# Retuning the front phase: where token gates live (SBUF or PSUM) and when the edge-scan chunks run

A Trainium2 kernel in raw Bass, reviewed for correctness before it was run.

## The reference

~~~python
import numpy as np
import jax
import jax.numpy as jnp
def _softmax(x, axis=-1):
    return jax.nn.softmax(x, axis=axis)
def _gelu(x):
    return jax.nn.gelu(x, approximate=True)
def _silu(x):
    return jax.nn.silu(x)
def _sigmoid(x):
    return jax.nn.sigmoid(x)
def _layernorm(x, axis=-1, eps=1e-05):
    m = jnp.mean(x, axis=axis, keepdims=True)
    v = jnp.var(x, axis=axis, keepdims=True)
    return (x - m) / jnp.sqrt(v + eps)
def _scatter_add(tgt, idx, src, axis=0):
    return tgt.at[idx].add(src)
def _segment_sum(src, seg, n):
    return jax.ops.segment_sum(src, seg, n)
kernel_name = 'mk_vit_tower_cls_d1_tok_img256_r4_2c8682'
def setup_inputs(seed: int=0):
    np.random.seed(seed)
    _w = jnp.asarray
    def _rec_inputs():
        import jax
        import jax.numpy as jnp
        _rk = jax.random.key(seed)
        x = -0.000202321 + 1.00025 * jax.random.normal(jax.random.fold_in(_rk, 1), (16, 64, 56, 56), jnp.float32)
        cls_tok = 0.02 * jax.random.normal(jax.random.fold_in(_rk, 5), (1, 1, 64), jnp.float32)
        return (x, cls_tok)
    x, cls_tok = _rec_inputs()
    def _L0_tok_setup():
        import jax, jax.numpy as jnp
        import numpy as np
        B, C, H, W = (8, 64, 56, 56)
        K = 3
        def _unfold3x3(x):
            b, c, h, w = x.shape
            xp = jnp.pad(x, ((0, 0), (0, 0), (1, 1), (1, 1)))
            patches = jnp.stack([xp[:, :, i:i + h, j:j + w] for i in range(K) for j in range(K)], axis=2)
            return patches.reshape(b, c * K * K, h * w).transpose(0, 2, 1)
        key = jax.random.key(seed)
        ks = jax.random.split(key, 8)
        d = C * K * K
        s1 = 1.0 / np.sqrt(d)
        s2 = 1.0 / np.sqrt(C)
        return {'x': jax.random.normal(ks[0], (B, C, H, W), jnp.float32), 'W1': jax.random.uniform(ks[1], (d, C), jnp.float32, -s1, s1), 'b1': jax.random.uniform(ks[2], (C,), jnp.float32, -s1, s1), 'W2': jax.random.uniform(ks[3], (C, d), jnp.float32, -s2, s2), 'b2': jax.random.uniform(ks[4], (d,), jnp.float32, -s2, s2), 'W3': jax.random.uniform(ks[5], (d, C), jnp.float32, -s1, s1), 'b3': jax.random.uniform(ks[6], (C,), jnp.float32, -s1, s1)}
    _L0_tok_all = _L0_tok_setup()
    _L0_tok_in = {k: v for k, v in _L0_tok_all.items() if k in ('W1', 'b1', 'W2', 'b2', 'W3', 'b3')}
    del _L0_tok_all
    def _L0_attn_setup():
        import jax, jax.numpy as jnp
        import numpy as np
        P = 64
        H = 64
        L = 1024
        BATCH = 4
        A_MAX = 1.0
        def _binary_op(q_i, q_j):
            A_i, b_i = q_i
            A_j, b_j = q_j
            iA, iB, iC, iD = jnp.split(A_i, 4, axis=-1)
            jA, jB, jC, jD = jnp.split(A_j, 4, axis=-1)
            A_new = jnp.concatenate([jA * iA + jB * iC, jA * iB + jB * iD, jC * iA + jD * iC, jC * iB + jD * iD], axis=-1)
            b1, b2 = jnp.split(b_i, 2, axis=-1)
            b_new = jnp.concatenate([jA * b1 + jB * b2, jC * b1 + jD * b2], axis=-1)
            return (A_new, b_new + b_j)
        key = jax.random.key(seed)
        k_u, k_a, k_b, k_c, k_d, k_dt = jax.random.split(key, 6)
        inv_sqrt_h = 1.0 / np.sqrt(H)
        inv_sqrt_p = 1.0 / np.sqrt(P)
        return {'input_sequence': jax.random.normal(k_u, (BATCH, L, H), dtype=jnp.float32), 'A_diag': jax.random.uniform(k_a, (P,), dtype=jnp.float32) * A_MAX, 'B': jax.random.uniform(k_b, (P, H, 2), minval=-inv_sqrt_h, maxval=inv_sqrt_h, dtype=jnp.float32), 'C': jax.random.uniform(k_c, (H, P, 2), minval=-inv_sqrt_p, maxval=inv_sqrt_p, dtype=jnp.float32), 'D': jax.random.normal(k_d, (H,), dtype=jnp.float32), 'dt': jax.random.normal(k_dt, (P,), dtype=jnp.float32) * 0.5}
    _L0_attn_all = _L0_attn_setup()
    _L0_attn_in = {k: v for k, v in _L0_attn_all.items() if k in ('A_diag', 'B', 'C', 'D', 'dt')}
    del _L0_attn_all
    def _L0_ffn_setup():
        import jax, jax.numpy as jnp
        import numpy as np
        B, N, D = (16, 1024, 64)
        NUM_EXPERTS, TOP_K, HEADS = (4, 2, 4)
        N_EDGES = 262144
        LN_EPS = 1e-05
        def _layernorm(x, g, b):
            mu = x.mean(-1, keepdims=True)
            var = ((x - mu) ** 2).mean(-1, keepdims=True)
            return (x - mu) * jax.lax.rsqrt(var + LN_EPS) * g + b
        def _forward(x, edge_index, W_gat, att_src, att_dst, b_gat, ln_gamma, ln_beta, W1, b1, W2, b2):
            Bc, Nc, Dc = x.shape
            M = Bc * Nc
            x_flat = x.reshape(M, Dc)
            h = (x_flat @ W_gat).reshape(M, HEADS, NUM_EXPERTS)
            loops = jnp.arange(M, dtype=edge_index.dtype)
            src = jnp.concatenate([edge_index[0], loops])
            dst = jnp.concatenate([edge_index[1], loops])
            a_src = (h * att_src).sum(-1)
            a_dst = (h * att_dst).sum(-1)
            e = jax.nn.leaky_relu(a_src[src] + a_dst[dst], negative_slope=0.2)
            e_max = jax.ops.segment_max(e, dst, num_segments=M)
            ee = jnp.exp(e - e_max[dst])
            denom = jax.ops.segment_sum(ee, dst, num_segments=M)
            alpha = ee / (denom[dst] + 1e-16)
            msg = h[src] * alpha[:, :, None]
            agg = jax.ops.segment_sum(msg, dst, num_segments=M).reshape(M, HEADS * NUM_EXPERTS) + b_gat
            scores = _layernorm(agg, ln_gamma, ln_beta).reshape(M, HEADS, NUM_EXPERTS).mean(1)
            scores = scores.reshape(Bc, Nc, NUM_EXPERTS)
            topk_s, topk_i = jax.lax.top_k(scores, TOP_K)
            w = jax.nn.softmax(topk_s, axis=-1)
            out = jnp.zeros_like(x)
            for ei in range(NUM_EXPERTS):
                g = jnp.where(topk_i == ei, w, 0.0).sum(-1)
                hh = jax.nn.gelu(x @ W1[ei] + b1[ei], approximate=False)
                out = out + g[..., None] * (hh @ W2[ei] + b2[ei])
            return out
        key = jax.random.key(seed)
        ks = jax.random.split(key, 8)
        s = 0.05
        return {'x': jax.random.normal(ks[0], (B, N, D), jnp.float32), 'W_gat': jax.random.normal(ks[1], (D, HEADS * NUM_EXPERTS), jnp.float32) * s, 'att_src': jax.random.normal(ks[2], (HEADS, NUM_EXPERTS), jnp.float32) * s, 'att_dst': jax.random.normal(ks[3], (HEADS, NUM_EXPERTS), jnp.float32) * s, 'b_gat': jnp.zeros((HEADS * NUM_EXPERTS,), jnp.float32), 'ln_gamma': jnp.ones((HEADS * NUM_EXPERTS,), jnp.float32), 'ln_beta': jnp.zeros((HEADS * NUM_EXPERTS,), jnp.float32), 'W1': jax.random.normal(ks[4], (NUM_EXPERTS, D, 2 * D), jnp.float32) * s, 'b1': jnp.zeros((NUM_EXPERTS, 2 * D), jnp.float32), 'W2': jax.random.normal(ks[5], (NUM_EXPERTS, 2 * D, D), jnp.float32) * s, 'b2': jnp.zeros((NUM_EXPERTS, D), jnp.float32), 'edge_index': jax.random.randint(ks[6], (2, N_EDGES), 0, B * N, jnp.int32)}
    _L0_ffn_all = _L0_ffn_setup()
    _L0_ffn_in = {k: v for k, v in _L0_ffn_all.items() if k in ('W_gat', 'att_src', 'att_dst', 'b_gat', 'ln_gamma', 'ln_beta', 'W1', 'b1', 'W2', 'b2', 'edge_index')}
    del _L0_ffn_all
    return {'x': x, 'cls_tok': cls_tok, 'L0_tok_W1': _L0_tok_in['W1'], 'L0_tok_b1': _L0_tok_in['b1'], 'L0_tok_W2': _L0_tok_in['W2'], 'L0_tok_b2': _L0_tok_in['b2'], 'L0_tok_W3': _L0_tok_in['W3'], 'L0_tok_b3': _L0_tok_in['b3'], 'L0_attn_A_diag': _L0_attn_in['A_diag'], 'L0_attn_B': _L0_attn_in['B'], 'L0_attn_C': _L0_attn_in['C'], 'L0_attn_D': _L0_attn_in['D'], 'L0_attn_dt': _L0_attn_in['dt'], 'L0_ffn_W_gat': _L0_ffn_in['W_gat'], 'L0_ffn_att_src': _L0_ffn_in['att_src'], 'L0_ffn_att_dst': _L0_ffn_in['att_dst'], 'L0_ffn_b_gat': _L0_ffn_in['b_gat'], 'L0_ffn_ln_gamma': _L0_ffn_in['ln_gamma'], 'L0_ffn_ln_beta': _L0_ffn_in['ln_beta'], 'L0_ffn_W1': _L0_ffn_in['W1'], 'L0_ffn_b1': _L0_ffn_in['b1'], 'L0_ffn_W2': _L0_ffn_in['W2'], 'L0_ffn_b2': _L0_ffn_in['b2'], 'L0_ffn_edge_index': _L0_ffn_in['edge_index']}
def reference(x, cls_tok, L0_tok_W1, L0_tok_b1, L0_tok_W2, L0_tok_b2, L0_tok_W3, L0_tok_b3, L0_attn_A_diag, L0_attn_B, L0_attn_C, L0_attn_D, L0_attn_dt, L0_ffn_W_gat, L0_ffn_att_src, L0_ffn_att_dst, L0_ffn_b_gat, L0_ffn_ln_gamma, L0_ffn_ln_beta, L0_ffn_W1, L0_ffn_b1, L0_ffn_W2, L0_ffn_b2, L0_ffn_edge_index):
    import jax
    import jax.numpy as jnp
    def _L0_tok_ref(x, W1, b1, W2, b2, W3, b3):
        import jax, jax.numpy as jnp
        import numpy as np
        B, C, H, W = (8, 64, 56, 56)
        K = 3
        def _unfold3x3(x):
            b, c, h, w = x.shape
            xp = jnp.pad(x, ((0, 0), (0, 0), (1, 1), (1, 1)))
            patches = jnp.stack([xp[:, :, i:i + h, j:j + w] for i in range(K) for j in range(K)], axis=2)
            return patches.reshape(b, c * K * K, h * w).transpose(0, 2, 1)
        t = _unfold3x3(x)
        h1 = jax.nn.relu(jnp.einsum('bld,dc->blc', t, W1) + b1)
        s = jax.nn.sigmoid(jnp.einsum('blc,cd->bld', h1, W2) + b2)
        out = jnp.einsum('bld,dc->blc', t * s, W3) + b3
        return out
    def _L0_attn_ref(input_sequence, A_diag, B, C, D, dt):
        import jax, jax.numpy as jnp
        import numpy as np
        P = 64
        H = 64
        L = 1024
        BATCH = 4
        A_MAX = 1.0
        def _binary_op(q_i, q_j):
            A_i, b_i = q_i
            A_j, b_j = q_j
            iA, iB, iC, iD = jnp.split(A_i, 4, axis=-1)
            jA, jB, jC, jD = jnp.split(A_j, 4, axis=-1)
            A_new = jnp.concatenate([jA * iA + jB * iC, jA * iB + jB * iD, jC * iA + jD * iC, jC * iB + jD * iD], axis=-1)
            b1, b2 = jnp.split(b_i, 2, axis=-1)
            b_new = jnp.concatenate([jA * b1 + jB * b2, jC * b1 + jD * b2], axis=-1)
            return (A_new, b_new + b_j)
        B_c = B[..., 0] + 1j * B[..., 1]
        C_c = C[..., 0] + 1j * C[..., 1]
        dts = jax.nn.sigmoid(dt)
        Ad = jax.nn.relu(A_diag)
        S = 1.0 + dts ** 2 * Ad
        M11 = 1.0 - dts ** 2 * Ad / S
        M12 = -dts * Ad / S
        M21 = dts / S
        M22 = 1.0 / S
        M = jnp.concatenate([M11, M12, M21, M22])
        def single(u):
            Bu = u.astype(B_c.dtype) @ B_c.T
            M_el = jnp.broadcast_to(M, (u.shape[0], 4 * Ad.shape[0]))
            F = jnp.concatenate([M11 * Bu * dts, M21 * Bu * dts], axis=-1)
            _, xs = jax.lax.associative_scan(_binary_op, (M_el, F))
            ys = xs[:, Ad.shape[0]:]
            return (ys @ C_c.T).real + D * u
        return jax.vmap(single)(input_sequence)
    def _L0_ffn_ref(x, W_gat, att_src, att_dst, b_gat, ln_gamma, ln_beta, W1, b1, W2, b2, edge_index):
        import jax, jax.numpy as jnp
        import numpy as np
        B, N, D = (16, 1024, 64)
        NUM_EXPERTS, TOP_K, HEADS = (4, 2, 4)
        N_EDGES = 262144
        LN_EPS = 1e-05
        def _layernorm(x, g, b):
            mu = x.mean(-1, keepdims=True)
            var = ((x - mu) ** 2).mean(-1, keepdims=True)
            return (x - mu) * jax.lax.rsqrt(var + LN_EPS) * g + b
        def _forward(x, edge_index, W_gat, att_src, att_dst, b_gat, ln_gamma, ln_beta, W1, b1, W2, b2):
            Bc, Nc, Dc = x.shape
            M = Bc * Nc
            x_flat = x.reshape(M, Dc)
            h = (x_flat @ W_gat).reshape(M, HEADS, NUM_EXPERTS)
            loops = jnp.arange(M, dtype=edge_index.dtype)
            src = jnp.concatenate([edge_index[0], loops])
            dst = jnp.concatenate([edge_index[1], loops])
            a_src = (h * att_src).sum(-1)
            a_dst = (h * att_dst).sum(-1)
            e = jax.nn.leaky_relu(a_src[src] + a_dst[dst], negative_slope=0.2)
            e_max = jax.ops.segment_max(e, dst, num_segments=M)
            ee = jnp.exp(e - e_max[dst])
            denom = jax.ops.segment_sum(ee, dst, num_segments=M)
            alpha = ee / (denom[dst] + 1e-16)
            msg = h[src] * alpha[:, :, None]
            agg = jax.ops.segment_sum(msg, dst, num_segments=M).reshape(M, HEADS * NUM_EXPERTS) + b_gat
            scores = _layernorm(agg, ln_gamma, ln_beta).reshape(M, HEADS, NUM_EXPERTS).mean(1)
            scores = scores.reshape(Bc, Nc, NUM_EXPERTS)
            topk_s, topk_i = jax.lax.top_k(scores, TOP_K)
            w = jax.nn.softmax(topk_s, axis=-1)
            out = jnp.zeros_like(x)
            for ei in range(NUM_EXPERTS):
                g = jnp.where(topk_i == ei, w, 0.0).sum(-1)
                hh = jax.nn.gelu(x @ W1[ei] + b1[ei], approximate=False)
                out = out + g[..., None] * (hh @ W2[ei] + b2[ei])
            return out
        return _forward(x, edge_index, W_gat, att_src, att_dst, b_gat, ln_gamma, ln_beta, W1, b1, W2, b2)
    h = _L0_tok_ref(x, L0_tok_W1, L0_tok_b1, L0_tok_W2, L0_tok_b2, L0_tok_W3, L0_tok_b3)
    h = jnp.concatenate([jnp.broadcast_to(cls_tok, (h.shape[0], 1, h.shape[2])), h], axis=1)
    h = h + _L0_attn_ref(_layernorm(h, axis=-1), L0_attn_A_diag, L0_attn_B, L0_attn_C, L0_attn_D, L0_attn_dt)
    h = h + _L0_ffn_ref(_layernorm(h, axis=-1), L0_ffn_W_gat, L0_ffn_att_src, L0_ffn_att_dst, L0_ffn_b_gat, L0_ffn_ln_gamma, L0_ffn_ln_beta, L0_ffn_W1, L0_ffn_b1, L0_ffn_W2, L0_ffn_b2, L0_ffn_edge_index)
    return h
_drawn_inputs = setup_inputs
def setup_inputs(seed=0):
    import zlib
    import numpy as np
    out = dict(_drawn_inputs(seed))
    spreads = {'L0_ffn_b_gat': (0.0, 0.8),
     'L0_ffn_ln_gamma': (1.0, 0.6),
     'L0_ffn_ln_beta': (0.0, 0.8),
     'L0_ffn_b1': (0.0, 0.8),
     'L0_ffn_b2': (0.0, 0.8)}
    factors = {'L0_tok_b1': 8.0,
     'L0_ffn_W_gat': 6.455,
     'L0_ffn_att_src': 8.0,
     'L0_ffn_att_dst': 8.0,
     'L0_ffn_W1': 5.213,
     'L0_ffn_W2': 4.894}
    for name, (base, spread) in spreads.items():
        noise = np.random.default_rng([zlib.crc32(name.encode()), seed]).standard_normal(out[name].shape)
        drawn = base * np.exp(spread * noise) if base else spread * noise
        out[name] = jnp.asarray(drawn.astype(out[name].dtype))
    for name, factor in factors.items():
        out[name] = (out[name] * factor).astype(out[name].dtype)
    return out
~~~

## The kernel before

This version passed the check below.

Parts that the change does not touch are left out, as marked.

~~~python
import concourse.bass as bass
from concourse import mybir
from contextlib import ExitStack
f32 = mybir.dt.float32
i32 = mybir.dt.int32
bf16 = mybir.dt.bfloat16
ALU = mybir.AluOpType
ACT = mybir.ActivationFunctionType
AX = mybir.AxisListType
IMAGES, CH, SIDE = 16, 64, 56
TOKENS = SIDE * SIDE
SEQ = TOKENS + 1
NODES = IMAGES * SEQ
ROWS = 8
CHUNK = ROWS * SIDE
CHUNKS = TOKENS // CHUNK
STEPS = CHUNK + 1
PAD = SIDE + 2
TAPS = 9
FOLD = 4
FP = CHUNK // FOLD
HEADS, EXPERTS = 4, 4
HE = HEADS * EXPERTS
HIDDEN = 128
TW = HE + 2 * HEADS
VW = HEADS + HE
RW = 2 * HEADS + HE
GRAPH_NODES = 16 * 1024
EDGES = 262144
P = 128
COLS = EDGES // P
HALF = COLS // 2
KEY_BASE = 0x30000000
NODE_SHIFT = 14
NODE_MASK = (1 << NODE_SHIFT) - 1
SAMPLE = 32
SAMPLES = COLS // SAMPLE
GRAPH_IMAGES = -(-GRAPH_NODES // SEQ)
EPS = 1e-5
DENOM_EPS = 1e-16
BIG = 1.0e30
TAP_PAIRS = 4
TILES = 2 * TAP_PAIRS + 1
LAST_TILE = TILES - 1
SLOTS = 3
SLOT_ROWS = ROWS + 2
def run(image, first=0, last=CHUNKS):
    return [(image, c) for c in range(first, last)]
LANES = [run(0) + run(1) + run(2, 2) +
         run(6) + run(7) + run(8) + run(9) + run(10) + run(11, 5),
         run(2, 0, 2) + run(3) + run(4) + run(5, 0, 3) +
         run(5, 3) + run(11, 0, 5) + run(12) + run(13) + run(14) + run(15)]
NSTEP = len(LANES[0])
GRAPH_STEPS = 19
EMPTY = 4
TURNS = list(range(GRAPH_STEPS)) + [None] * EMPTY + list(range(GRAPH_STEPS, NSTEP)) + [None] * 4
assert len(LANES[1]) == NSTEP and sorted(LANES[0] + LANES[1]) == [(n, c) for n in range(IMAGES) for c in range(CHUNKS)]
def stored_after(j):
    nodes = set(range(0, NODES, SEQ))
    for lane in LANES:
        for image, c in lane[:j + 1]:
            n0 = image * SEQ + 1 + c * CHUNK
            nodes.update(range(n0, n0 + CHUNK))
    return {k for k in range(GRAPH_NODES // P) if nodes.issuperset(range(k * P, (k + 1) * P))}
TILES_AFTER = [sorted(stored_after(j) - (stored_after(j - 1) if j else set())) for j in range(GRAPH_STEPS)]
assert sum(len(t) for t in TILES_AFTER) == P
def spans(tiles):
    out = []
    for k in tiles:
        if out and out[-1][1] == k:
            out[-1][1] = k + 1
        else:
            out.append([k, k + 1])
    return out
SC = 128
SIZES = [SC] * (COLS // SC - 1) + [96, 32]
SCHUNKS = len(SIZES)
FROM = [sum(SIZES[:k]) for k in range(SCHUNKS)]
assert sum(SIZES) == COLS
def gathered(k):
    return 16 * sum(SIZES[k % 2:k + 1:2])
NO_EDGES = EDGES + P
NT = 512
FF = NT // P
PAIR = 2 * NT
OUT_PAIRS = -(-(NODES - GRAPH_NODES) // PAIR)
GRAPH_PAIRS = GRAPH_NODES // PAIR
PAIRS = OUT_PAIRS + GRAPH_PAIRS
GK = 89
GATE_BATCHES = [GRAPH_NODES, GRAPH_NODES + P * GK, NODES - P * GK]
NODE_BATCHES = [(0, 24), (24, 56), (56, 88), (88, 112), (112, 128)]
NB = 32
SORT_AT = 4
SEARCH_AT = 12
FIRST_SEARCHED = 112
STARTS_AT = 26
ENDS_AT = 22
RAW_AT = 26
PSUM_FROM = GRAPH_STEPS + 4
EARLY_STEPS = 17
SCAN_AFTER_TURN = {31: 0, 37: 1, 43: 2, 49: 3, 54: 4, 59: 5, 63: 6}
SCAN_AFTER_PAIR = {4: 7, 14: 8, 24: 9, 35: 10, 44: 11}
GROUP = 4
def turn_source(phase, back):
    src = 0
    for n in range(phase):
        src = 1 - src ^ n % 2
    return 1 - src ^ phase % 2 if back else src
SORTED_IN = 1 - turn_source(6, 1)
def wait(eng, sem, value):
    if value > 0:
        eng.wait_ge(sem, value)
def build(nc, x, cls_tok, tokW1, tokb1, tokW2, tokb2, tokW3, tokb3, A_diag, Bmat, Cmat, Dvec, dtv,
          W_gat, att_src, att_dst, b_gat, ln_gamma, ln_beta, W1, b1, W2, b2, edges, out):
    keys_d = nc.dram_tensor("keys_d", [P * SAMPLES, SAMPLE], f32, kind="Internal").ap()
    starts_d = nc.dram_tensor("starts_d", [GRAPH_NODES + 1, 1], i32, kind="Internal").ap()
    adst_d = nc.dram_tensor("adst_d", [EDGES + P, HEADS], f32, kind="Internal").ap()
    table = nc.dram_tensor("table", [NODES, TW], f32, kind="Internal").ap()
    h_tok = nc.dram_tensor("h_tok", [NODES, CH], f32, kind="Internal").ap()
    xnT = nc.dram_tensor("xnT", [CH, NODES], f32, kind="Internal").ap()
    partial = nc.dram_tensor("partial", [NO_EDGES + 1, RW], f32, kind="Internal").ap()
    outputs_d = nc.dram_tensor("outputs_d", [2 * GRAPH_PAIRS * P, FF * EXPERTS * CH], f32, kind="Internal").ap()
    gates = nc.dram_tensor("gates", [NODES, EXPERTS], f32, kind="Internal").ap()
    ctx = ExitStack()
    with ctx:
        def sb(name, shape, dt=f32):
            return ctx.enter_context(nc.sbuf_tensor(name, shape, dt))
        def sem(name):
            return ctx.enter_context(nc.semaphore(name))
        ident = sb("ident", [P, P])
        part_i = sb("part_i", [P, 1], i32)
        part_f = sb("part_f", [P, 1])
        signs = sb("signs", [P, 8])
        bits_i = sb("bits_i", [P, 8], i32)
        bits_f = sb("bits_f", [P, 8])
        center = sb("center", [P, P])
        mean = sb("mean", [P, P])
        eps_c = sb("eps_c", [P, 1])
        w1 = sb("w1", [P, TAP_PAIRS, CH])
        w1s = sb("w1s", [P, P])
        w2 = sb("w2", [P, TAP_PAIRS * P])
        w2s = sb("w2s", [P, P])
        w3 = sb("w3", [P, TAP_PAIRS, CH])
        w3s = sb("w3s", [P, P])
        tb1 = sb("tb1", [P, 1])
        tb2 = sb("tb2", [P, TAP_PAIRS + 1])
        tb3 = sb("tb3", [P, 1])
        b_sb = sb("b_sb", [P, 2 * CH])
        c_sb = sb("c_sb", [2 * CH, CH])
        d_sb = sb("d_sb", [P, 1])
        cls_c = sb("cls_c", [CH, 1])
        adiag = sb("adiag", [P, 1])
        dts = sb("dts", [P, 1])
        wproj = sb("wproj", [P, TW])
        wproj2 = sb("wproj2", [P, 2 * TW])
        att_bc = sb("att_bc", [P, 2, HE])
        wtmp = sb("wtmp", [P, 2, HE])
        par = sb("par", [P, 16])
        start = sb("start", [P, 2])
        carry = sb("carry", [P, 2 * IMAGES])
        zrow = sb("zrow", [P, PAD])
        base = sb("base", [P, EXPERTS])
        bgat = sb("bgat", [P, HE])
        gam = sb("gam", [P, HE])
        bet = sb("bet", [P, HE])
        betsum = sb("betsum", [P, EXPERTS])
        ns = sb("ns", [P, COLS])
        src_i = sb("src_i", [P, COLS], i32)
        ring_all = sb("ring", [P, 2 * SC * TW + COLS])
        ring = [ring_all[:, n * SC * TW:(n + 1) * SC * TW].rearrange("p (a b) -> p a b", b=TW) for n in range(2)]
        assert RW == TW
        HW = HEADS * SC
        early_i = sb("early_i", [P, 3 * HW + HEADS * (SC + 1)])
        raw = [early_i[:, n * HW:(n + 1) * HW].rearrange("p (a b) -> p a b", b=HEADS) for n in range(2)]
        ad = early_i[:, 2 * HW:3 * HW].rearrange("p (a b) -> p a b", a=HEADS)
        mx = early_i[:, 3 * HW:3 * HW + HEADS * (SC + 1)].rearrange("p (a b) -> p a b", a=HEADS)
        e = sb("e", [P, HEADS, SC])
        ex = sb("ex", [P, 2, HEADS, SC])
        msg = sb("msg", [P, HE, SC])
        nb = sb("nb", [P, SC])
        cad = sb("cad", [P, HEADS])
        car = sb("car", [P, RW])
        place = sb("place", [P, P], i32)
        ends_i = sb("ends_i", [P, P], i32)
        fs = sb("fs", [P, 1])
        hs = sb("hs", [P, 1])
        idx = sb("idx", [P, 4], i32)
        idxf = sb("idxf", [P, 4])
        arow = sb("arow", [P, TW])
        ends = sb("ends", [P, 3, VW])
        cin = sb("cin", [P, 2, VW])
        fix = sb("fix", [P, RW])
        fm = sb("fm", [P, 3, VW])
        fixed = sb("fixed", [P, RW])
        none = sb("none", [1, RW])
        keys = [ring_all[:, (2 + n) * COLS:(3 + n) * COLS] for n in range(2)]
        dst_in = ns[:, :].bitcast(i32)
        dst_i = early_i[:, 0:COLS].bitcast(i32)
        dst_f = keys[0]
        own_a = e[:, :, :].rearrange("p a b -> p (a b)").rearrange("p (a b) -> p a b", b=HEADS)
        SB = SAMPLES // 4
        oh = [[ring_all[:, n * SB * P // 2:(n + 1) * SB * P // 2].bitcast(bf16)
               .rearrange("p (a b) -> p a b", b=SB) for n in (2 * q, 2 * q + 1)] for q in range(2)]
        iota_wide = ex[:, :, :, :].rearrange("p z a b -> p (z a b)").bitcast(bf16).rearrange("p (a b) -> p a b", b=SB)
        blocks = ring_all[:, 0:P * SAMPLE].rearrange("p (a b) -> p a b", b=SAMPLE)
        rowbase = sb("rowbase", [P, 1])
        ARENA = 28056
        arena = sb("arena", [P, ARENA])
        at = [0]
        def carve(shape, dt=f32, pool=arena, limit=ARENA):
            n = 1
            for d in shape:
                n *= d
            words = n if dt != bf16 else n // 2
            v = pool[:, at[0]:at[0] + words]
            at[0] += words
            assert at[0] <= limit, at[0]
            v = v if dt == f32 else v.bitcast(dt)
            if len(shape) == 2:
                v = v.rearrange("p (a b) -> p a b", a=shape[0])
            if len(shape) == 3:
                v = v.rearrange("p (a b c) -> p a b c", a=shape[0], b=shape[1])
            return v
        early_words = msg[:, :, :].rearrange("p a b -> p (a b)")
        def early(shape, dt=f32):
            return carve(shape, dt, early_words, HE * SC)
        key = early_words[:, 0:COLS]
        above, below, shift, zero_f, start_f, incl, next_f = [early([P]) for n in range(7)]
        iota_i, node_i, found_i, starts_i = [early([P], i32) for n in range(4)]
        beyond = early([1])
        iota_b = early([P], bf16)
        smp_i = early([2, SAMPLES], i32)
        smp = early([2, SAMPLES], bf16)
        at[0] = 0
        xa = [carve([SLOTS, SLOT_ROWS * PAD]) for n in range(2)]
        xd = [carve([SLOTS, CHUNK]) for n in range(2)]
        xc = carve([SLOTS, CHUNK])
        prod = carve([TILES, CHUNK])
        gate = [carve([CHUNK]) for n in range(3)]
        h1 = carve([CHUNK])
        sq1, sq2 = [carve([CHUNK]) for n in range(2)]
        std1, std2 = sq1, sq2
        hT = [carve([CHUNK]) for n in range(4)]
        u = [carve([CHUNK]) for n in range(3)]
        fin = [carve([CHUNK]) for n in range(4)]
        y = [carve([CHUNK]) for n in range(2)]
        h2 = [carve([CHUNK]) for n in range(2)]
        xn = [carve([CHUNK]) for n in range(2)]
        tab_a, tab_b, tab_k, tab_c = [carve([STEPS]) for n in range(4)]
        t_out = [carve([FOLD, 2 * TW]) for n in range(2)]
        h_out = [carve([FOLD, P]) for n in range(2)]
        at[0] = 0
        xf = [carve([NT]) for n in range(2)]
        hr = [carve([2, FF, CH]) for n in range(2)]
        gf = [carve([2, FF, EXPERTS]) for n in range(2)]
        hh = [carve([2, EXPERTS, NT]) for n in range(2)]
        yT = [carve([2, NT]) for n in range(2)]
        yb = [carve([FF, EXPERTS, CH]) for n in range(3)]
        yc = carve([FF, 2, CH])
        yo = [carve([2, FF, CH]) for n in range(2)]
        ycopy = [carve([FF * EXPERTS * CH]) for n in range(2)]
        th = carve([GK, HE])
        gt = carve([GK, HE])
        g1 = carve([P, HEADS])
        g2 = carve([GK, HEADS])
        g3 = carve([GK, HEADS])
        r1 = carve([GK])
        r2 = carve([GK, EXPERTS - 1])
        last_ring = (SCHUNKS - 1) % 2
        own = ring[1 - last_ring]
        nrow_at = [last_ring * SC * TW + n * NB * RW for n in range(2)]
        nrow = [ring_all[:, n0:n0 + NB * RW].rearrange("p (a b) -> p a b", b=RW) for n0 in nrow_at]
        self_e = carve([P, HEADS])
        sw = carve([2, NB, HEADS])
        msum = carve([NB, HE])
        fw1 = carve([EXPERTS, HIDDEN])
        fw2 = carve([EXPERTS, CH])
        fb1 = carve([EXPERTS])
        fb2 = carve([2])
        endsT = carve([3, P])[0:VW, :, :]
        nbT = carve([P])[0:VW, :]
        mcT = carve([P + 1])[0:VW, :]
        vcT = carve([P + 1])[0:VW, :]
        exT = carve([2, P])[0:VW, :, :]
        yback = [hh[n // 2][:, n % 2, :, :].rearrange("p e n -> p (e n)")[:, 0:FF * EXPERTS * CH] for n in range(4)]
        ps = ctx.enter_context(nc.psum_tensor("ps", [P, 8 * NT]))
        def bank(n, k=1):
            return ps[:, n * NT:(n + k) * NT]
        names = """consts pads_zero edges_in weights_in cls_ps cls_sb cls_in cls_st par_act par_dve wp1
            turned sorted_part half_turned upper_copied prev_ready prev_done prev_read keys_st samples_ready samples_read hist_done
            rowbase_in rowbase_done wide_ready search_ready search0 search1 starts_found shifted starts_ready starts_st ends_in place_f_ready
            place_turned place_ready own_in0 own_in1 rows_ready scattered0 scattered1 zeroed arow_in
            x0 x1 x2 conv_done h1_done g_ps gate_done prod_done tok_done hT_done cent_done sq_done
            var_done std1_done u_done bu_done fin_read y_done co_done h2_done cent2_done sq2_done var2_done ln2_done
            std2_done xn_done tmH_done tmX_done tmH_out tmX_out tm_st0 tm_st1 front_over
            raw0 raw1 gath00 gath01 gath10 gath11 scan_used res_st0 res_st1 ex_in ex_done
            ends_ready endsT_done cin_ready exT_in exT_done cin_done fix_in fix_ex fix_exd fixed_ready fixed_st
            expert_in th_in g_sq g_std g_e g_ex gt_ready gt_st ffx0 ffx1 ff0 ff1 out0 out1 hid_done hh_done s_done yT_done
            y_done2 y_read y_copied yst0 yst1 yo_done rows_in nrow00 nrow01 nrow10 nrow11 node_used w_in w_ex
            yin0 yin1 yin2 yin3 yb_read
            halves_gated halves_summed halves_out""".split()
        S = {n: sem(n) for n in names}
# ... lines 303 to 316 left out
        WEIGHT_LOADS = 44
        FRONT_OVER = 4
        HALVES = 2 * OUT_PAIRS
# ... lines 320 to 351 left out
        def gate_of(s, t):
            return bank(1 + t % 3)[:, 0:CHUNK] if s >= PSUM_FROM else gate[t % 3]
        def pair_node(k):
            return (GRAPH_NODES + k * PAIR if k < OUT_PAIRS - 1 else
# ... lines 356 to 358 left out
        def _(sp):
# ... lines 360 to 470 left out
            for turn, s in enumerate(TURNS):
# ... lines 472 to 475 left out
                if j is not None:
                    store_step(j)
                if j is not None and 0 < j < GRAPH_STEPS:
                    load_own(j - 1)
                if j == GRAPH_STEPS - 1:
                    load_own(j)
                    sp.sem_inc(S["rows_ready"], 1)
                if s is not None and s + SLOTS < NSTEP:
                    sp.wait_ge(S["prod_done"], TILES * (s + 1))
                    load_rows(s + SLOTS)
                search_moves(s)
                if s == RAW_AT:
# ... lines 488 to 490 left out
                    load_raw(1)
                if turn in SCAN_AFTER_TURN:
                    scan_moves(SCAN_AFTER_TURN[turn])
            for q in range(2):
                sp.wait_ge(tm_st[q], 96 * (NSTEP // 2))
            sp.sem_inc(S["front_over"], 1)
            sp.wait_ge(S["front_over"], FRONT_OVER)
# ... lines 498 to 530 left out
            for k in range(PAIRS):
# ... lines 532 to 540 left out
                else:
                    for z in range(2):
                        hidx = 2 * (k - OUT_PAIRS) + z
                        sp.wait_ge(S["y_copied"], hidx + 1)
                        d(outputs_d[hidx * P:(hidx + 1) * P, :], ycopy[z]).then_inc(yst[z], 16)
                if k in SCAN_AFTER_PAIR:
                    scan_moves(SCAN_AFTER_PAIR[k])
            for z in range(2):
                sp.wait_ge(yst[z], 16 * GRAPH_PAIRS)
            def load_y(hidx):
                d(yback[hidx % 4], outputs_d[hidx * P:(hidx + 1) * P, :]).then_inc(yin[hidx % 4], 16)
            for hidx in range(4):
                load_y(hidx)
            for k in range(max(SCAN_AFTER_PAIR.values()) + 1, SCHUNKS - 1):
                scan_moves(k)
            sp.wait_ge(res_st[1 - last_ring], 16 * len(SIZES[1 - last_ring::2]))
# ... lines 557 to 573 left out
        def _(pool):
# ... lines 575 to 663 left out
            for k in range(SCHUNKS):
                if k == 1:
                    for j in range(EARLY_STEPS, GRAPH_STEPS):
                        wait(pool, own_in[j % 2], own_count(j))
                        for tile_k in TILES_AFTER[j]:
# ... lines 669 to 692 left out
        def _(pe):
# ... lines 694 to 696 left out
            N = IMAGES
# ... lines 698 to 758 left out
            def gate_pair(s, i):
                if i == 0:
                    pe.wait_ge(S["h1_done"], s + 1)
                wait(pe, S["prod_done"] if s >= PSUM_FROM else S["gate_done"], TILES * s + 2 * i - 1)
                for z in range(2):
                    mm(bank(1 + (2 * i + z) % 3)[:, 0:CHUNK], w2[lower_upper(z), i * P:(i + 1) * P],
                       h1[lower_upper(z), :], start=True, stop=True).then_inc(S["g_ps"], 1)
            def gate_last(s):
                pe.wait_ge(S["prod_done"] if s >= PSUM_FROM else S["gate_done"], TILES * s + LAST_TILE - 2)
                mm(bank(1 + LAST_TILE % 3)[:, 0:CHUNK], w2s[:, :], h1, start=True, stop=True).then_inc(S["g_ps"], 1)
            def project_pair(s, i, normed):
# ... lines 770 to 781 left out
            for turn, s in enumerate(TURNS):
# ... lines 783 to 788 left out
                if j3 is not None:
                    wait(pe, S["h1_done"], min(first + 1, NSTEP))
                    pe.wait_ge(S["h2_done"], j3 + 1)
                    for i in range(FOLD):
# ... lines 793 to 826 left out
                if j2 is not None:
                    pe.wait_ge(S["h2_done"], j2 + 1)
                    mm(bank(6)[:, 0:CHUNK], center[:, :], h2[j2 % 2], start=True, stop=True)\
                        .then_inc(S["cent2_done"], 1)
                if tok and s + 1 < NSTEP:
                    conv(s + 1, begun(turn - 3))
                if j2 is not None:
# ... lines 834 to 917 left out
        def _(act):
# ... lines 919 to 924 left out
            N = IMAGES
# ... lines 926 to 954 left out
            def sigmoids(s, first, last):
                for t in range(first, last):
                    act.wait_ge(S["g_ps"], TILES * s + t + 1)
                    if s < PSUM_FROM:
                        wait(act, S["prod_done"], TILES * s + t - 2)
                    a(gate_of(s, t), bank(1 + t % 3)[:, 0:CHUNK], ACT.Sigmoid, bias=tb2[:, t // 2:t // 2 + 1])\
# ... lines 961 to 966 left out
            for turn, s in enumerate(TURNS):
# ... lines 968 to 1007 left out
                if j2 is not None:
                    a(std2, std2, ACT.Exp, scale=-0.5).then_inc(S["std2_done"], 1)
                if turn in SCAN_AFTER_TURN:
                    scan_exp(SCAN_AFTER_TURN[turn])
                if tok and s + 1 < NSTEP:
                    relu(s + 1)
                if tok:
# ... lines 1015 to 1055 left out
            for k in range(PAIRS):
# ... lines 1057 to 1068 left out
                with_bias(k, 1)
                if k in SCAN_AFTER_PAIR:
                    scan_exp(SCAN_AFTER_PAIR[k])
            copy_out(PAIRS - 1, 1)
            for k in range(max(SCAN_AFTER_PAIR.values()) + 1, SCHUNKS):
                scan_exp(k)
            nc.scalar.preload_act_table_set("natural_log_exp_and_others")
# ... lines 1076 to 1091 left out
        def _(dve):
# ... lines 1093 to 1236 left out
            N = IMAGES
# ... lines 1238 to 1456 left out
            for turn, s in enumerate(TURNS):
                tok, j0, j1, j2 = s is not None, stage(turn, 1), stage(turn, 2), stage(turn, 3)
                from_psum = begun(turn) >= PSUM_FROM
                if j1 is not None:
                    dve.wait_ge(S["bu_done"], j1 + 1)
# ... lines 1462 to 1504 left out
                if j0 is not None:
                    dve.wait_ge(S["std1_done"], j0 + 1)
                if s == PSUM_FROM:
                    v.tensor_copy(rate_ps, p_(3))
                if j1 is not None and from_psum:
# ... lines 1510 to 1541 left out
                if s == ENDS_AT:
                    node_ends()
                if turn in SCAN_AFTER_TURN:
                    scan(SCAN_AFTER_TURN[turn])
            v.drain()
            v.nop().then_inc(S["front_over"], 1)
            dve.wait_ge(S["front_over"], FRONT_OVER)
            seq(lambda: v.tensor_reduce(betsum[:, :], bet[:, :].rearrange("p (h e) -> p e h", h=HEADS), AX.X, ALU.add))
            def gate_fn(n, K, A1):
                T, G = th[:, 0:K, :], gt[:, 0:K, :]
                R, W = r1[:, 0:K], r2[:, 0:K, :]
# ... lines 1553 to 1607 left out
            for k in range(PAIRS):
                if k < OUT_PAIRS:
                    for z in range(2):
                        dve.wait_ge(S["y_done2"], 2 * k + z + 1)
                        combine(k, z)
                if k in SCAN_AFTER_PAIR:
                    scan(SCAN_AFTER_PAIR[k])
            for k in range(max(SCAN_AFTER_PAIR.values()) + 1, SCHUNKS):
                scan(k)
            v.tensor_copy(ends[:, 0, 0:HEADS], car[:, 0:HEADS])
# ... lines 1618 to 1661 left out
            for n, (k0, k1) in enumerate(NODE_BATCHES):
                K = k1 - k0
                nr = nrow[n % 2][:, 0:K, :]
                ks_n = slice(k0, k1)
                T = th[:, 0:K, :]
# ... lines 1667 to 1698 left out
_TAP_ORDER = [0, 1, 3, 4, 6, 7, 2, 5, 8]
def kernel(**inputs):
# ... lines 1701 to 1727 left out
    args = [nc.dram_tensor("in_" + k, a.shape, mybir.dt.from_np(a.dtype), kind="ExternalInput").ap()
            for k, a in arrays.items()]
    args.append(nc.dram_tensor("out", [NODES, CH], f32, kind="ExternalOutput").ap())
# ... lines 1731 to 1734 left out
~~~

## The change

The token-mixing front can keep its sigmoid gates in SBUF tiles or leave them in their PSUM banks from step `PSUM_FROM` on. This version sets `PSUM_FROM = NSTEP`, so every step uses the three SBUF `gate` tiles. The scan chunks are spread again to fit the new balance: six inside the front turns, four inside the expert pairs and the rest after them.

~~~diff
--- before.py
+++ after.py
@@ -95,12 +95,12 @@
 FIRST_SEARCHED = 112
 STARTS_AT = 26
 ENDS_AT = 22
 RAW_AT = 26
-PSUM_FROM = GRAPH_STEPS + 4
+PSUM_FROM = NSTEP
 EARLY_STEPS = 17
-SCAN_AFTER_TURN = {31: 0, 37: 1, 43: 2, 49: 3, 54: 4, 59: 5, 63: 6}
-SCAN_AFTER_PAIR = {4: 7, 14: 8, 24: 9, 35: 10, 44: 11}
+SCAN_AFTER_TURN = {32: 0, 39: 1, 46: 2, 53: 3, 60: 4, 63: 5}
+SCAN_AFTER_PAIR = {2: 6, 15: 7, 30: 8, 44: 9}
 GROUP = 4
 def turn_source(phase, back):
     src = 0
     for n in range(phase):
~~~

## The check

The check is the build for the chip, then a run in the instruction-level simulator with its race detector on. The run must end, and the outputs must be finite and agree with the reference within bounds. The ways it can end:

A. it passes
B. a data race: two accesses to the same memory (SBUF, PSUM or DRAM) that nothing orders, a PSUM bank conflict among them
C. a semaphore race: a wait that different increments can meet, or an increment or clear that is not ordered with a wait and can change what the wait sees
D. deadlock or hang: instructions wait on each other for ever, whether the build finds the cycle, the simulator stops, or the run times out
E. NaN or inf turns up in an output or on the way
F. wrong values: finite, but they differ from the reference by more than the check allows
G. a read of memory that was never written or still holds another tile's data, or an access out of bounds
H. the build refuses the kernel: no space, an operand or instruction that the hardware rules do not allow, or a check of the builder such as low-precision accumulation
I. the chip stops the program with an error

## The review, before the run

Sizes first. `CHUNKS` is 7, `NSTEP` is 56 and `GRAPH_STEPS` is 19. `TURNS` has 64 entries: steps 0–18, four empty turns (19–22), steps 19–55 (turns 23–59) and four empty turns (60–63). `SCHUNKS` is 17, `OUT_PAIRS` 34 and `PAIRS` 50.

**Scan schedule.** The turn map gives chunks 0–5, the pair map 6–9, and the tail loops start at `max(SCAN_AFTER_PAIR.values()) + 1` = 10. Every chunk is issued once and in order. The keys reach turn 63 and pair 44, both inside their loops. SP, ACT and DVE read the same maps, so their relative order holds. Pool's `for k in range(SCHUNKS)` does not read them. The first scan moves from turn 31 to 32, still after `RAW_AT` (step 26, turn 30). Safe as far as shown.

**Gate tiles, ACT to the product.** `gate_of` now always returns `gate[t % 3]`. With `TILES` = 9, divisible by three, the rotation carries across steps. `wait(act, S["prod_done"], TILES * s + t - 2)` frees a tile after the product three places earlier. Steps 0–22 already ran this way. Safe.

**Gate banks, PE to ACT.** PE rewrites banks 1–3 after `gate_done` reaches `TILES * s + 2 * i - 1`. For a pair, that means the sigmoids three places before its later tile have left the bank. `gate_last` waits for `TILES * s + 6`, which covers tile 5, the previous user of its bank. Both counts agree with the path steps 0–22 took. Safe.

**Speed.** Products now read two SBUF inputs. The Trainium skill's SBUF page says such Vector work contends with GpSimd reads. That costs time, not correctness.

**The rate constant on DVE.** This deserves the least trust. Three lines must agree:

- `from_psum = begun(turn) >= PSUM_FROM`
- `if s == PSUM_FROM: v.tensor_copy(rate_ps, p_(3))`
- `if j1 is not None and from_psum:`

The first counts steps; the second needs a step with that exact number. The largest step is 55, so `s == 56` never holds and the shown copy never runs.

`begun` is not shown, but its use pins it down. PE waits on `min(first + 1, NSTEP)`, whose cap matters only if the count reaches `NSTEP`. The old version also needed `from_psum` to turn true no earlier than the turn that makes the copy. So `begun(turn)` is most likely the number of steps in `TURNS[:turn]`: equal to `s` on a token turn and 56 on turns 60–63.

On those turns `56 >= 56` is true. With `j1 = stage(turn, 2)`, turn 60 gives step 54 and turn 61 gives step 55. DVE therefore enters the PSUM branch for the last two steps of both lanes. That branch directly follows the copy and almost certainly uses `rate_ps` as the recurrence's rate.

In the old version the copy ran at step 23 (turn 27), the first turn where `from_psum` held. Now nothing shown has written `rate_ps`. The name and the surrounding code suggest spare PSUM columns, since a 512-word bank holds 448 token columns. By the skill's PSUM page, only a write changes the data there; a `start` matmul clears status bits, not bytes. If nothing in the setup touched those columns, the scan reads never-written memory, which the simulator holds as NaN. If setup left something finite there, the result is a wrong decay rate instead.

What could save it is a `begun` that stops below 56, or a branch that does not read `rate_ps`. The cap in PE's wait argues against the first, and the copy's position against the second.

**Numerics.** Gate dtype and arithmetic do not otherwise change.

Chances: A 13%, B 4%, C 1%, D 4%, E 27%, F 10%, G 39%, H 1%, I 1%.

Forecast: G

## The result

The version produced NaN or inf.

~~~text
NonfiniteError: arena has 3 nonfinite elements, 2.34375%
~~~

## The repair

A later version passed the same check. Against the failing version:

~~~diff
--- before.py
+++ after.py
@@ -90,19 +90,19 @@
 GATE_BATCHES = [GRAPH_NODES, GRAPH_NODES + P * GK, NODES - P * GK]
 NODE_BATCHES = [(0, 24), (24, 56), (56, 88), (88, 112), (112, 128)]
 NB = 32
 SORT_AT = 4
 SEARCH_AT = 12
 FIRST_SEARCHED = 112
 STARTS_AT = 26
 ENDS_AT = 22
 RAW_AT = 26
-PSUM_FROM = NSTEP
+PSUM_FROM = NSTEP + 1
 EARLY_STEPS = 17
 SCAN_AFTER_TURN = {32: 0, 39: 1, 46: 2, 53: 3, 60: 4, 63: 5}
 SCAN_AFTER_PAIR = {2: 6, 15: 7, 30: 8, 44: 9}
 GROUP = 4
 def turn_source(phase, back):
     src = 0
     for n in range(phase):
         src = 1 - src ^ n % 2
     return 1 - src ^ phase % 2 if back else src
~~~

## Why

The switch into PSUM mode has two conditions on DVE, and the change made them disagree. One is `from_psum = begun(turn) >= PSUM_FROM`. The other is `if s == PSUM_FROM:` followed by `v.tensor_copy(rate_ps, p_(3))`. `PSUM_FROM = NSTEP` is 56, while `s` runs only from 0 to 55, so that copy never executes.

`begun` is left out above. Read as the number of steps in `TURNS[:turn]`, it reaches 56 on turns 60–63. The old version supports that reading: with 23, the copy stands at step 23, turn 27, which is the first turn where such a count reaches 23. On turns 60 and 61, `j1 = stage(turn, 2)` gives steps 54 and 55 if a stage is one turn. DVE therefore enters `if j1 is not None and from_psum` for the last two steps of both lanes, with `rate_ps` never set by that copy.

Those steps are chunks 5 and 6 of image 11 in lane 0 and of image 15 in lane 1.

The message gives 3 elements as 2.34375%. Since 3 / 0.0234375 = 128, the operand held 128 elements. That fits one column across 128 partitions, such as the last state of one chunk that starts the next. It does not fit a whole `[128, 448]` tile.

Three of 128 also says something about `rate_ps`. Had every partition of it been NaN, a column computed from it should be nonfinite in all 128. The likelier reading is that `rate_ps` held finite leftovers of earlier PSUM use. If the rate multiplies the state once per column, a recurrence over 448 columns from a state near 1 with a rate of about 1.22 or more in magnitude grows past the fp32 limit, since 1.22 to the power 448 is about e^89. Three partitions with such a leftover would overflow, and the others would be finite but wrong. The message names `arena`, where `u`, `y`, `fin` and `h2` lie, not `ps`.

The repair is one line, `PSUM_FROM = NSTEP + 1`. Now neither `s` (at most 55) nor `begun(turn)` (at most 56 on the reading above) reaches 57, so the PSUM branch is never entered and needs no `rate_ps`. Uses that compare `s`, such as `gate_of`, `gate_pair` and `gate_last`, act the same under 56 and 57. The repaired run passed, so the failure hung on a use of `PSUM_FROM` that tells 56 from 57. This is a cure: the branch is off as a whole. The copy and the branch keep their two separate conditions, so another threshold could part them again.

The repair leaves `SCAN_AFTER_TURN` and `SCAN_AFTER_PAIR` as they were in the failing version, so the new scan schedule alone does not cause the failure.

The evidence does not settle the shape and place of `rate_ps`, what it held, which arena buffer was reported, or the exact turn. It also does not print the branch body, so that it reads `rate_ps` is inferred from the copy's name and place.

## On a chip

Yes, by inference. The Trainium skill's PSUM page says that PSUM data persists across executes and that nothing resets it within a process, so if `rate_ps` lies in PSUM, as its name suggests, the branch would take whatever it last held as its rate. The tokens of the last two steps in each lane would be expected to come out wrong or nonfinite; this was not run on a chip.

## The review in hindsight

The review named the cause: the copy that cannot run at `s == 56`, `begun` reaching 56 on turns 60–63, and steps 54 and 55 entering the branch. The repair bears this out. It then chose G, and the result was E, which it gave 27%.

The step that went wrong is "If nothing in the setup touched those columns, the scan reads never-written memory, which the simulator holds as NaN." It preferred unwritten memory without a line to show it. Its other case, "If setup left something finite there, the result is a wrong decay rate instead", stopped too soon. `CHUNK` is 448, and if the rate acts once per column, as the reference's recurrence over tokens suggests, a leftover of only about 1.22 takes a state near 1 past the fp32 limit within one chunk. That arithmetic was available before any run and moves the finite case towards E.

The place of `rate_ps` is left out above and could not be checked.

## What to carry to other kernels

When a mode is turned off by moving its threshold to the end of a range, evaluate every comparison at that end value. A count of steps begun can reach `NSTEP` while a step index stops at `NSTEP - 1`. Where one condition guards the setup and another guards the use, check that the use cannot hold on a trip where the setup never did, drain turns included. A stale factor in a long recurrence can show up as inf in a few partitions, so a small nonfinite count does not rule out an operand that was never set.
